# A change to a kernel

A Trainium2 kernel in raw Bass. Each change is traced through the code before it is run; then its result is given, and at the end why.

## The inputs

The reference program's inputs, by name, type and shape:

~~~text
x: float32 [8, 512, 256]
ctx_1024: float32 [8, 512, 256]
mask_BxS2_ff0: float32 [8, 512]
mask_Bx1xS_if1: int32 [8, 1, 512]
g_xattn: float32 [2]
g_ffn: float32 [2]
L0_xattn_Wq: float32 [256, 256]
L0_xattn_bq: float32 [256]
L0_xattn_Wk: float32 [256, 256]
L0_xattn_bk: float32 [256]
L0_xattn_Wv: float32 [256, 256]
L0_xattn_bv: float32 [256]
L0_xattn_Wp: float32 [256, 256]
L0_xattn_bp: float32 [256]
L0_ffn_gate_weight: float32 [32, 256]
L0_ffn_gate_up_proj: float32 [32, 384, 256]
L0_ffn_down_proj: float32 [32, 256, 192]
L1_xattn_Wq: float32 [256, 256]
L1_xattn_bq: float32 [256]
L1_xattn_Wk: float32 [256, 256]
L1_xattn_bk: float32 [256]
L1_xattn_Wv: float32 [256, 256]
L1_xattn_bv: float32 [256]
L1_xattn_Wo: float32 [256, 256]
L1_xattn_bo: float32 [256]
L1_ffn_wg: float32 [256, 8]
L1_ffn_w1: float32 [8, 256, 1024]
L1_ffn_b1: float32 [8, 1024]
L1_ffn_w2: float32 [8, 1024, 256]
L1_ffn_b2: float32 [8, 256]
~~~

## The kernel

This version passes the check below. Parts that the changes do not touch are left out, as marked.

~~~python
from contextlib import ExitStack
import concourse.bass as bass
from concourse import mybir
from concourse.alu_op_type import AluOpType as ALU
F32 = mybir.dt.float32
BF16 = mybir.dt.bfloat16
U32 = mybir.dt.uint32
I32 = mybir.dt.int32
ACT = mybir.ActivationFunctionType
AX = mybir.AxisListType
P = 128
B, S, D = 8, 512, 256
T = B * S
HEADS, DH = 16, 16
NT = S // P
# ... lines 16 to 65 left out
def constants(c, g_xattn, g_ffn, table, rows1, x1, x3):
    nc, ctx = c.nc, c.ctx
    c.ident = sb(c, ctx, "ident", [P, P])
    c.identb = sb(c, ctx, "identb", [P, P], BF16)
    c.before = sb(c, ctx, "before", [P, P], BF16)
    c.onesb = sb(c, ctx, "onesb", [P, P], BF16)
# ... lines 72 to 89 left out
    with ExitStack() as tmp:
# ... lines 91 to 108 left out
        def _(dve):
# ... lines 110 to 113 left out
            dve.memset(c.onesb[:, :], 1.0)
# ... lines 115 to 128 left out
        def _(pool):
# ... lines 130 to 146 left out
            pool.memset(c.ident[:, :], 0.0)
# ... lines 148 to 152 left out
            for m in (c.ident, c.identb):
                pool.affine_select(out=m[:, :], in_=m[:, :], compare_op=ALU.not_equal, fill=1.0,
# ... lines 155 to 164 left out
TRIPS = {
# ... lines 166 to 178 left out
N_HI = SLOTS // P
ONE_HOT_AT = (1, 4, 6, 7, 9, 10, 12, 14, 19, 20, 21, 22, 23, 24, 25, 26)
def whole_banks():
    return {u: ((u // NT, u % NT, 0),) for u in range(STEPS)}
def shared_banks():
    banks = {}
    for h in range(0, HEADS, 2):
        u = NT * h
        banks[u] = ((h, 0, 0), (h, 2, P))
        banks[u + 2] = ((h, 3, 0),)
        banks[u + 3] = ((h, 1, 0), (h + 1, 1, 2 * P))
        banks[u + 5] = ((h + 1, 0, 0), (h + 1, 2, P))
        banks[u + 7] = ((h + 1, 3, 0),)
    return banks
def attention(c, layer, x_in, ctx_in, mask, wq, bq, wk, bk, wv, bv, wp, bp, wroute, x_out, rows,
              qk_dram, mask_dram, tot0=None, token=None):
    nc = c.nc
    causal = layer == 0
    E = E0 if layer == 0 else E1
    CAP = CAP0 if layer == 0 else CAP1
    W = W0 if layer == 0 else W1
    NSEL = 1 if layer == 0 else 2
    NK = K0 if layer == 0 else K1
    NSCAT = NT * NK
    NOWHERE = NOWHERE0 if layer == 0 else NOWHERE1
    N_LINK = 18 if layer == 0 else 16
    ROW_MASK = STACK
    ROW_SHIFT = STACK + 3 if causal else STACK
    ROWS = ROW_SHIFT + 3
    HALF = HEADS // 2
    MAX_BANKS = shared_banks() if causal else whole_banks()
    N_MAX = len(MAX_BANKS)
    MAX_NO = {u: i for i, u in enumerate(sorted(MAX_BANKS))}
    with ExitStack() as ctx:
        t_ = lambda name, shape, dt=F32: sb(c, ctx, f"{name}_{layer}", shape, dt)
        phase_sems = ctx.enter_context(Semaphores(nc))
# ... lines 215 to 221 stand in the diff
        crow = t_("crow", [P, NT, D])
        xn = t_("xn", [P, NT, D])
        xT = t_("xT", [P, NC, S])
        cT = t_("cT", [P, NC, S])
        yT = t_("yT", [P, NC, S])
        onT = t_("onT", [P, NC, S])
        qk = t_("qk", [P, 2, NC, S])
        parts = t_("parts", [P, 2, 3, NC, S], BF16)
        qst = [t_(f"qst{i}", [ROWS, HEADS, S], BF16) for i in range(2)]
        kst = [t_(f"kst{i}", [ROWS, HEADS, S], BF16) for i in range(2)]
        va = [t_(f"va{i}", [P, NT, HEADS, 32]) for i in range(3)]
        pt = t_("pt", [P, 8, S])
        oT = [t_(f"oT{i}", [P, S]) for i in range(2)]
        on = t_("on", [P, NT, D])
        rec4 = t_("rec4", [P, NT, 4])
        nmx = t_("nmx", [P, NT, HEADS])
        m3 = [t_(f"m3_{i}", [P, NT, 3, HALF], BF16) for i in range(2)]
        m3T = [t_(f"m3T{i}", [3 * HALF, S], BF16) for i in range(2)]
        st6, mv = t_("st6", [P, NT, 6]), t_("mv", [P, NT, 2])
        st6b, mvb = t_("st6b", [P, NT, 6]), t_("mvb", [P, NT, 2])
        rstd, rstdb = t_("rstd", [P, NT]), t_("rstdb", [P, NT])
        shift1, shift2, minus1, minus2 = (t_(n, [P, NT]) for n in ("shift1", "shift2", "minus1", "minus2"))
        N_ROW = 2 if layer else 1
        rowb = [t_(f"rowb{i}", [P, NT, W]) for i in range(N_ROW)]
        lgs, ex, rep = t_("lgs", [P, NT, E]), t_("ex", [P, NT, E]), t_("rep", [P, NT, E])
        lmx, rec = t_("lmx", [P, NT]), t_("rec", [P, NT])
        v8, k8 = t_("v8", [P, NT, 8]), t_("k8", [P, NT, 8])
        i8 = t_("i8", [P, NT, 8], U32)
        i8f = t_("i8f", [P, NT, 8])
        sel = t_("sel", [P, NSEL, NT, E], BF16)
        selsum = t_("selsum", [P, NT, E])
        pos, okay = t_("pos", [P, NSEL, NT, E]), t_("okay", [P, NSEL, NT, E])
        base = t_("base", [P, NSEL, E])
        idx = [t_(f"idx{i}", [P, NT, 8], U32) for i in range(2)]
        if layer == 0:
            lo_u, hi_u = t_("lo_u", [P, NT, 8], U32), t_("hi_u", [P, NT, 8], U32)
            lo_f, hi_f = t_("lo_f", [P, NT, 8]), t_("hi_f", [P, NT, 8])
            lo1 = [t_(f"lo1_{i}", [P, 8, P], BF16) for i in range(2)]
            hv = [t_(f"hv{i}", [P, 8, N_HI], BF16) for i in range(2)]
# ... lines 261 to 267 stand in the diff
        mxb = [bank_(f"mxb{i}") for i in range(N_MX)]
# ... lines 269 to 278 stand in the diff
            if layer == 0:
                route_nat = pt[0:E0, 0, 0:D]
                mrow = pt[0:B, 1, 0:S]
                mparts = parts[0:B, 0, 0:3, 0, :]
            else:
                nat = [pt[:, i, 0:NC * D].rearrange("p (c n) -> p c n", c=NC) for i in range(4)]
                mrow_i = kst[1][0:3, :, :].rearrange("p h s -> p (h s)").bitcast(I32)
                mcol_i = xT[0:B * NT, 0, 0:P].bitcast(I32)
                mcol = xT[0:B * NT, 1, 0:P]
            block = tmp.enter_context(nc.Block())
            n_w = 16 * (4 + 1) if layer == 0 else 16 * 4
            n_b = 16 * (5 if layer == 0 else 7)
            @block.sync
            def _(sp):
                for i, (w, s_) in enumerate(((wq, wq_s), (wk, wk_s), (wv, wv_s), (wp, wp_s))):
                    dst = s_[:, :, :] if layer == 0 else nat[i]
                    sp.dma_start(dst, w.rearrange("(c p) n -> p c n", p=P)).then_inc(w_in, 16)
                for b_, s_ in ((bk, bk_s), (bv, bv_s)):
                    sp.dma_start(s_[:, :], b_.rearrange("(c p) -> p c", p=P), allow_slow_non_contiguous=True).then_inc(b_in, 16)
                sp.dma_start(b_f[0], bp.partition_broadcast(3)).then_inc(b_in, 16)
                if layer == 0:
                    sp.dma_start(bq_s[:, :], bq.rearrange("(c p) -> p c", p=P), allow_slow_non_contiguous=True).then_inc(b_in, 16)
                    sp.dma_start(mrow, mask).then_inc(b_in, 16)
                    sp.dma_start(route_nat, wroute).then_inc(w_in, 16)
                else:
                    sp.dma_start(b_f[1], bq.partition_broadcast(3)).then_inc(b_in, 16)
                    sp.dma_start(mrow_i, mask.partition_broadcast(3)).then_inc(b_in, 16)
                    sp.dma_start(mcol_i, mask.rearrange("(n p) -> n p", p=P)).then_inc(b_in, 16)
                    sp.dma_start(wr_s[:, :, :], wroute.rearrange("(c p) e -> p c e", p=P)).then_inc(b_in, 16)
                sp.wait_ge(stack_ones, 1)
                ones = m3T[0][0:3, :].unsqueeze(1).to_broadcast([3, HEADS, S])
                for i in range(2):
                    sp.dma_start(kst[i][ROW_SHIFT:ROW_SHIFT + 3, :, :], ones).then_inc(w_ones, 16)
                    if causal:
                        sp.dma_start(qst[i][ROW_MASK:ROW_MASK + 3, :, :], ones).then_inc(w_ones, 16)
                if layer == 0:
                    sp.wait_ge(m_rdy, 6)
                    sp.dma_start(mask_dram.rearrange("r b s -> b r s"), mparts).then_inc(m_out, 16)
                    sp.wait_ge(m_out, 16)
                sp.wait_ge(w_ones, 64 if causal else 32)
            @block.tensor
            def _(pe):
                pe.wait_ge(w_in, n_w)
                if layer == 0:
                    for cc in range(NC):
                        last = pe.transpose(work[0][:, cc * E0:(cc + 1) * E0], route_nat[:, cc * P:(cc + 1) * P], c.ident[0:E0, 0:E0])
                    last.then_inc(w_t, 1)
                else:
                    for m, bank in enumerate((work[0], work[1], mxb[0], mxb[1])):
                        for co in range(NC):
                            for ci in range(NC):
                                last = pe.transpose(bank[:, ci * D + co * P:ci * D + (co + 1) * P],
                                                    nat[m][:, co, ci * P:(ci + 1) * P], c.ident[:, :])
                        last.then_inc(w_t, 1)
                    pe.wait_ge(m_t, 2)
                    pe.transpose(stb[0][:, 0:B * NT], mcol, c.ident[0:B * NT, 0:B * NT]).then_inc(w_t, 1)
                pe.wait_ge(bv_rdy, 2)
                for ci in range(NC):
                    last = pe.matmul(ob[0:3, 0:D], bv3[:, ci, :], wp_s[:, ci, :], start=ci == 0, stop=ci == NC - 1)
                last.then_inc(bv_out, 1)
            @block.vector
            def _(dve):
                dve.memset(m3T[0][:, :], 1.0).then_inc(stack_ones, 1)
# ... lines 342 to 350 stand in the diff
                    for r in range(3):
                        dve.wait_ge(m_rdy, 1 + 2 * r)
                        dve.tensor_copy(mparts[:, r, :], mrow).then_inc(m_rdy, 1)
                        if r < 2:
                            dve.wait_ge(m_rdy, 2 + 2 * r)
                            dve.tensor_tensor(mrow, mrow, mparts[:, r, :], ALU.subtract).then_inc(m_rdy, 1)
                    dve.wait_ge(w_in, n_w)
                    dve.tensor_scalar(wp_s[:, :, :], wp_s[:, :, :], c.gates[:, 0:1], None, ALU.mult).then_inc(bv_rdy, 1)
                    dve.wait_ge(w_t, 1)
# ... lines 360 to 366 stand in the diff
                    dve.wait_ge(w_t, 4)
                    dve.tensor_scalar(wp_s[:, :, :], mxb[1][:, :].rearrange("p (c n) -> p c n", c=NC),
                                      c.gates[:, 1:2], None, ALU.mult).then_inc(bv_rdy, 1)
                    dve.wait_ge(w_t, 5)
                    dve.tensor_copy(maskc[:, :], stb[0][:, 0:B * NT]).then_inc(w_put, 1)
                n = [0]
                def chain(ins):
                    n[0] += 1
                    ins.then_inc(b_chain, 1)
                    dve.wait_ge(b_chain, n[0])
                def three(dst, src):
                    for r in range(3):
# ... lines 379 to 388 stand in the diff
                dve.wait_ge(bv_out, 1)
                chain(dve.tensor_tensor(b_f[0], b_f[0], ob[0:3, 0:D], ALU.add))
                three(bp3, b_f[0])
        names = ("x_in", "c_in", "res_in", "parts_out", "x_out", "scat0", "scat1", "shift_in0", "shift_in1",
                 "max_full", "max_free", "st_full", "st_free", "pt_free", "ob_evac",
                 "nchain", "stat_rdy", "pchain", "rstd_rdy", "xn_rdy", "hi_q", "hi_k", "rest_q", "rest_k", "mid_q", "mid_k",
                 "lo_q", "lo_k", "mchain0", "mchain1", "ochain", "nchain2", "stat2_rdy", "pchain2", "rstd2_rdy", "row_rdy",
                 "rchain", "lg_rdy", "ex_rdy", "sel_rdy", "idx_rdy", "mrdy", "gate_rdy", "row_out",
                 "hchain", "lo_rdy", "lchain")
        s = {n: sem(n) for n in names}
        full = {kind: sem(f"{kind}_full") for kind in PER_ITEM}
        evac = {kind: sem(f"{kind}_evac") for kind in PER_ITEM}
        stack_in = [[sem(f"stack_in{i}_{g}") for g in range(GROUPS)] for i in range(2)]
        N_STACK = 16 * (13 if causal else 12)
        block = ctx.enter_context(nc.Block())
        ITERATIONS = range(-3, B + 2)
        def item(it, k):
            return it + k if 0 <= it + k < B else None
        def bank_of(kind, t):
            return work[BANK[kind, t]]
        def rows_of(b):
            return slice(b * S, (b + 1) * S)
        def q_from(kt):
            return kt * P if causal else 0
        def k_to(qt):
            return (qt + 1) * P if causal else S
        @block.sync
        def _(sp):
            def load_x(n):
                wait(sp, s["xn_rdy"], n)
                sp.dma_start(xin[:, :, :], x_in[rows_of(n), :].rearrange("(t p) d -> p t d", p=P)).then_inc(s["x_in"], 16)
            def load_ctx(n):
                wait(sp, full["c"], 2 * n)
                sp.dma_start(crow[:, :, :], ctx_in[rows_of(n), :].rearrange("(t p) d -> p t d", p=P)).then_inc(s["c_in"], 16)
            def load_residual(b):
                wait(sp, s["x_out"], 16 * b)
                wait(sp, s["row_rdy"], b)
# ... lines 426 to 433 left out
            def stack(n, g):
# ... lines 435 to 437 left out
                for side, dst, terms in ((0, qst, Q_TERM), (1, kst, K_TERM)):
                    for r, term in enumerate(terms):
                        sp.dma_start(dst[par][DH * r:DH * r + DH, 4 * g:4 * g + 4, :],
                                     qk_dram[par][side, term].rearrange("(h d) s -> d h s", d=DH)[:, 4 * g:4 * g + 4, :]).then_inc(stack_in[par][g], 16)
                if causal:
                    sp.dma_start(kst[par][ROW_MASK:ROW_MASK + 3, 4 * g:4 * g + 4, :],
                                 mask_dram[:, n:n + 1, :].to_broadcast([3, 4, S])).then_inc(stack_in[par][g], 16)
# ... lines 445 to 459 left out
            for it in ITERATIONS:
# ... lines 461 to 465 left out
                if nn is not None and nn + 1 < B:
                    load_ctx(nn + 1)
                if n3 is not None and n3 + 1 < B:
# ... lines 469 to 484 left out
                if layer == 0 and cur is not None:
                    for dst in c.spares[cur::B]:
                        sp.dma_start(dst, c.blank[0:dst.shape[0], 0:dst.shape[1]]).then_inc(c.empty0, 16)
            sp.wait_ge(s["x_out"], 16 * B)
            if layer == 0:
                sp.wait_ge(s["row_out"], 16 * B)
                sp.wait_ge(c.empty0, 16 * len(c.spares))
        @block.tensor
        def _(pe):
# ... lines 494 to 500 left out
            def trip(kind, b, t, part):
                out = bank_of(kind, t)
                if part == 0:
                    bank_free(kind, b, t)
                if kind == "x" or kind == "c":
                    if t == 0:
                        if kind == "x":
                            pe.wait_ge(s["xn_rdy"], b + 1)
                        else:
                            pe.wait_ge(s["c_in"], 16 * (b + 1))
                    src = xn if kind == "x" else crow
                    for i in range(NT):
                        done = pe.transpose(out[:, i * P:(i + 1) * P], src[:, i, t * P:(t + 1) * P], c.ident[:, :])
                elif kind == "q":
                    if t == 0 and part == 0:
                        pe.wait_ge(evac["x"], 2 * b + 2)
                    done = pe.matmul(out[:, :], wq_s[:, part, t * P:(t + 1) * P], xT[:, part, :],
                                     start=part == 0, stop=part == 1 and not layer)
                    if layer and part == 1:
                        done = pe.matmul(out[:, :], bq3[:, t * P:(t + 1) * P], mask3[:, b * S:(b + 1) * S], start=False, stop=True)
                elif kind == "k":
                    if t == 0 and part == 0:
                        pe.wait_ge(evac["c"], 2 * b + 2)
                    done = pe.matmul(out[:, :], wk_s[:, part, t * P:(t + 1) * P], cT[:, part, :], start=part == 0, stop=part == 1)
                elif kind == "v":
                    tt = 2 * t + part
                    for ci in range(NC):
                        done = pe.matmul(out[:, part * D:(part + 1) * D], cT[:, ci, tt * P:(tt + 1) * P], wv_s[:, ci, :],
                                         start=ci == 0, stop=ci == NC - 1)
                elif kind == "o":
                    pe.wait_ge(s["ob_evac"], 4 * b + t + 1)
                    for i in range(NT):
                        done = pe.transpose(out[:, i * P:(i + 1) * P], oT[t % 2][:, i * P:(i + 1) * P], c.ident[:, :])
                elif kind == "n":
                    if t == 0:
                        pe.wait_ge(evac["o"], 4 * b + 4)
                    for i in range(NT):
                        done = pe.transpose(out[:, i * P:(i + 1) * P], on[:, i, t * P:(t + 1) * P], c.ident[:, :])
                elif kind == "p":
                    if t == 0 and part == 0:
                        pe.wait_ge(evac["n"], 2 * b + 2)
                    tt = 2 * t + part
# ... lines 543 to 549 stand in the diff
                    for i in range(NT):
                        done = pe.transpose(out[:, i * P:(i + 1) * P], rowb[b % N_ROW][:, i, t * P:(t + 1) * P], c.ident[:, :])
                elif kind == "lg":
                    pe.wait_ge(evac["y"], 2 * b + 2)
                    for i in range(NT):
                        for ci in range(NC):
                            done = pe.matmul(out[:, i * E:(i + 1) * E], yT[:, ci, i * P:(i + 1) * P], wr_s[:, ci, :],
                                             start=ci == 0, stop=ci == NC - 1)
                elif kind == "rank":
                    pe.wait_ge(s["sel_rdy"], b + 1)
                    for k in range(NSEL):
                        for i in range(NT + 1):
                            o = (k * (NT + 1) + i) * E
                            if i < NT:
                                done = pe.matmul(out[:, o:o + E], c.before[:, :], sel[:, k, i, :], start=True, stop=i == 0)
                            for ii in range(i):
                                done = pe.matmul(out[:, o:o + E], c.onesb[:, :], sel[:, k, ii, :],
                                                 start=i == NT and ii == 0, stop=ii == i - 1)
                elif kind == "list":
                    pe.wait_ge(s["lo_rdy"], 4 * b + part + 1)
                    for k in range(8):
                        done = pe.matmul(out[:, N_HI * part:N_HI * (part + 1)], lo1[part % 2][:, k, :], hv[part % 2][:, k, :],
                                         start=k == 0, stop=k == 7)
                else:
                    pe.wait_ge(s["mrdy"], 2 * b + t + 1)
                    for qt in range(NT):
                        done = pe.matmul(out[0:3 * HALF, qt * P:(qt + 1) * P],
                                         m3[t][:, qt, :, :].rearrange("p r h -> p (r h)"), c.identb[:, :], start=True, stop=True)
                if part == 1 or kind not in TWO_PARTS:
                    done.then_inc(full[kind], 1)
            def maxima(n, u):
                par = n % 2
                rows_used = STACK + 3 if causal else STACK
                if u % 16 == 0:
                    pe.wait_ge(stack_in[par][u // 16], N_STACK * (n // 2 + 1))
                if u not in MAX_BANKS:
                    return
# ... lines 587 to 595 left out
            def scores(b, u):
# ... lines 597 to 602 left out
                last = pe.matmul(out[:, q0:S], kst[par][0:ROWS, h, kt * P:(kt + 1) * P],
                                 qst[par][0:ROWS, h, q0:S], start=True, stop=not causal)
# ... lines 605 to 607 left out
            def values(b, g, kt):
# ... lines 609 to 614 left out
                for j in range(4):
                    last = pe.matmul(ob[32 * j:32 * j + 32, q0:S], va[b % 3][:, kt, 4 * g + j, :],
                                     pt[:, 4 * (kt % 2) + j, q0:S], start=kt == 0, stop=kt == NT - 1,
                                     tile_position=(0, 32 * j))
                last.then_inc(s["pt_free"], 1)
            for it in ITERATIONS:
                prev, cur, nxt = (item(it, k) for k in range(-1, 2))
                for u in range(STEPS):
# ... lines 623 to 630 left out
                    if u in TRIPS:
                        kind, k, t, part, _ = TRIPS[u]
                        if item(it, k) is not None and (kind != "list" or layer == 0):
                            trip(kind, item(it, k), t, part)
        @block.scalar
        def _(act):
            def exps(b, u):
# ... lines 638 to 641 left out
                act.activation(pt[:, u % 8, q_from(kt):S], stb[(STEPS * b + u) % N_ST][:, q_from(kt):S], ACT.Exp, scale=SCALE).then_inc(s["st_free"], 1)
# ... lines 643 to 646 left out
            def evacuate(kind, b, t):
# ... lines 648 to 666 left out
                else:
# ... lines 668 to 670 left out
                    if layer and side == 0:
                        hi = act.activation(parts[:, 0, 0, t, :], src[:, :], ACT.Copy)
                        done = act.activation(qk[:, 0, t, :], src[:, :], ACT.Copy)
                    else:
                        bias = (bq_s, bk_s)[side][:, t:t + 1]
                        hi = act.activation(parts[:, side, 0, t, :], src[:, :], ACT.Identity, bias=bias)
                        done = act.activation(qk[:, side, t, :], src[:, :], ACT.Identity, bias=bias)
                    if t == 1:
                        hi.then_inc(s["hi_" + kind], 1)
                    done.then_inc(evac[kind], 1)
# ... lines 681 to 711 left out
            for it in ITERATIONS:
                prev, cur, nxt, nn, n3 = (item(it, k) for k in range(-1, 4))
                for u in range(STEPS):
# ... lines 715 to 734 left out
                    if u in TRIPS:
                        kind, k, t, part, _ = TRIPS[u]
                        ours = kind in ("x", "c", "n", "y") or kind in ("q", "k", "v") and part == 1
# ... lines 738 to 740 left out
        def _(dve):
# ... lines 742 to 745 left out
            def norm1_mean(n):
# ... lines 747 to 751 left out
                dve.tensor_scalar(minus1[:, :], mv[:, :, 0], -1.0, None, ALU.mult).then_inc(s["stat_rdy"], 1)
# ... lines 753 to 779 left out
            def normalise(b, g):
# ... lines 781 to 786 left out
                dve.tensor_tensor(on[:, :, 4 * DH * g:4 * DH * (g + 1)].rearrange("p t (j d) -> p t j d", j=4), src[:, :, :, 0:DH],
                                  rec4[:, :, :].unsqueeze(3).to_broadcast([P, NT, 4, DH]), ALU.mult).then_inc(evac["o"], 1)
            def add_residual(b, t):
# ... lines 790 to 792 left out
                dve.tensor_tensor(xres[:, 2 * t:2 * t + 2, :], bank_of("p", t)[:, :].rearrange("p (t d) -> p t d", t=2),
                                  xres[:, 2 * t:2 * t + 2, :], ALU.add).then_inc(evac["p"], 1)
# ... lines 795 to 797 left out
            def norm2_mean(b):
# ... lines 799 to 803 left out
                dve.tensor_scalar(minus2[:, :], mvb[:, :, 0], -1.0, None, ALU.mult).then_inc(s["stat2_rdy"], 1)
            bc = lambda ap: ap.unsqueeze(2).to_broadcast([P, NT, E])
            def route(b, link):
# ... lines 807 to 823 left out
                elif link == 3:
                    if layer == 0:
                        dve.tensor_reduce(rec[:, :], v8[:, :, :], AX.X, ALU.add)
                        for i in range(NT):
                            last = dve.match_replace(rep[:, i, :], v8[:, i, :], ex[:, i, :], -1.0)
                    else:
                        dve.tensor_tensor(rec[:, :], v8[:, :, 0], v8[:, :, 1], ALU.add)
# ... lines 831 to 844 left out
                elif link == 6:
                    dve.sem_inc(s["sel_rdy"], 1)
                    last = dve.reciprocal(rec[:, :], rec[:, :])
                    if layer:
                        last = dve.tensor_tensor(selsum[:, :, :], sel[:, 0, :, :], sel[:, 1, :, :], ALU.add)
                elif link == 7:
                    last = dve.tensor_tensor(ex[:, :, :], ex[:, :, :], selsum[:, :, :], ALU.mult)
                elif link == 8:
                    if layer:
                        dve.tensor_scalar(rowb[b % N_ROW][:, :, D:D + 1], c.tok0[:, :].unsqueeze(2), float(S * b), None, ALU.add)
                    dve.tensor_tensor(rowb[b % N_ROW][:, :, W - E:W], ex[:, :, :], bc(rec[:, :]), ALU.mult).then_inc(s["gate_rdy"], 1)
                    dve.sem_inc(s["rchain"], 1)
                    return
                elif link == 9:
                    dve.wait_ge(full["rank"], b + 1)
                    for k in range(NSEL):
                        last = dve.tensor_tensor(pos[:, k, :, :], got[:, k, 0:NT, :],
                                                 base[:, k, :].unsqueeze(1).to_broadcast([P, NT, E]), ALU.add)
                elif link == 10:
                    dve.tensor_tensor(base[:, :, :], got[:, :, NT, :], base[:, :, :], ALU.add).then_inc(evac["rank"], 1)
# ... lines 865 to 869 left out
                elif link == 12:
                    last = dve.tensor_tensor(pos[:, :, :, :], pos[:, :, :, :], okay[:, :, :, :], ALU.mult)
                elif link == 13:
                    last = dve.tensor_tensor(pos[:, :, :, :], pos[:, :, :, :], sel[:, :, :, :], ALU.mult)
# ... lines 874 to 880 left out
                elif link == 15 and layer:
                    wait(dve, s[f"scat{b % 2}"], 16 * NSCAT * (b // 2))
                    dve.tensor_scalar(idx[b % 2][:, :, 0:NK], k8[:, :, 0:NK], -1.0, NOWHERE, ALU.mult, ALU.add).then_inc(s["idx_rdy"], 1)
                    dve.sem_inc(s["rchain"], 1)
                    return
                elif link == 15:
                    last = dve.tensor_scalar(idx[0][:, :, :], k8[:, :, :], -1.0, NOWHERE, ALU.mult, ALU.add)
# ... lines 888 to 896 left out
            def one_hot(b, t, piece):
# ... lines 898 to 907 left out
                else:
                    dve.wait_ge(s["hchain"], 4 * b + t + 1)
                    dve.tensor_scalar(hv[t % 2][:, :, :], hv[t % 2][:, :, :], c.tok1[:, 0:1], None, ALU.mult).then_inc(s["lo_rdy"], 1)
            def enlist(b):
# ... lines 912 to 914 left out
                if b:
                    dve.tensor_scalar(part_[:, :, :], got, 0.0, float(S * b), ALU.is_gt, ALU.mult)
                dve.tensor_tensor(listed[:, :, :], got, listed[:, :, :], ALU.add).then_inc(evac["list"], 1)
                dve.wait_ge(evac["list"], b + 1)
                if b:
                    dve.tensor_tensor(listed[:, :, :], listed[:, :, :], part_[:, :, :], ALU.add).then_inc(s["lchain"], 1)
                else:
                    dve.sem_inc(s["lchain"], 1)
            for it in ITERATIONS:
                done, prev, cur, nxt, nn, n3 = (item(it, k) for k in range(-2, 4))
                for u in range(STEPS):
                    if nxt is not None and u in MAX_BANKS:
                        maxima(nxt, u)
                    if layer == 0 and done is not None:
                        if u in ONE_HOT_AT:
                            one_hot(done, ONE_HOT_AT.index(u) // 4, ONE_HOT_AT.index(u) % 4)
                        if u == 29:
                            enlist(done)
# ... lines 933 to 965 left out
            if token is not None:
                dve.wait_ge(s["lchain"], B)
                dve.scalar_tensor_tensor(out=part_[:, :, :], in0=listed[:, :, :], scalar=0.0, in1=c.tile_no[:, :].rearrange("p (t h) -> p t h", t=NT),
                                         op0=ALU.is_gt, op1=ALU.mult).then_inc(s["lchain"], 1)
                dve.wait_ge(s["lchain"], B + 1)
                dve.tensor_tensor(listed[:, :, :], listed[:, :, :], part_[:, :, :], ALU.add).then_inc(s["lchain"], 1)
                dve.wait_ge(s["lchain"], B + 2)
                dve.tensor_reduce(found[:, :], listed[:, :, :].rearrange("p t h -> p h t"), AX.X, ALU.add).then_inc(s["lchain"], 1)
                dve.wait_ge(s["lchain"], B + 3)
                dve.scalar_tensor_tensor(out=missing[:, :], in0=found[:, :], scalar=0.0, in1=c.spare1[:, :],
                                         op0=ALU.is_equal, op1=ALU.mult).then_inc(s["lchain"], 1)
                dve.wait_ge(s["lchain"], B + 4)
                dve.scalar_tensor_tensor(out=token[:, :], in0=found[:, :], scalar=-1.0, in1=missing[:, :],
                                         op0=ALU.add, op1=ALU.add).then_inc(s["lchain"], 1)
            if tot0 is not None:
                dve.wait_ge(evac["rank"], B)
                dve.tensor_copy(tot0[:, :], base[:, 0, :]).then_inc(s["ochain"], 1)
        @block.gpsimd
        def _(pool):
            def norm1(n):
# ... lines 986 to 988 left out
                pool.tensor_scalar(rstd[:, :], mv[:, :, 1], EPS, None, ALU.add).then_inc(s["pchain"], 1)
# ... lines 990 to 992 left out
                if layer:
                    pool.tensor_tensor(rstd[:, :], rstd[:, :], maskc[:, n * NT:(n + 1) * NT], ALU.mult).then_inc(s["pchain"], 1)
                    pool.wait_ge(s["pchain"], at + 3)
                pool.tensor_tensor(shift1[:, :], minus1[:, :], rstd[:, :], ALU.mult).then_inc(s["rstd_rdy"], 1)
# ... lines 997 to 1007 left out
            def norm2(b):
                pool.wait_ge(s["stat2_rdy"], b + 1)
                pool.tensor_scalar(rstdb[:, :], mvb[:, :, 1], EPS, None, ALU.add).then_inc(s["pchain2"], 1)
# ... lines 1011 to 1013 left out
                pool.tensor_tensor(shift2[:, :], minus2[:, :], rstdb[:, :], ALU.mult).then_inc(s["rstd2_rdy"], 1)
# ... lines 1015 to 1020 left out
            for it in ITERATIONS:
                done, prev, nn, n3 = item(it, -2), item(it, -1), item(it, 2), item(it, 3)
                for u in range(STEPS):
                    if layer and done is not None and u in (0, 16, 18, 24):
                        quarter = (0, 16, 18, 24).index(u)
                        scatter(done, NSCAT // 4 * quarter, NSCAT // 4 * (quarter + 1))
# ... lines 1027 to 1038 left out
            if layer:
                for par in range(2):
                    pool.wait_ge(s[f"scat{par}"], 16 * NSCAT * (B // 2))
def experts0(c, table, gate_up, down, x, token):
    nc = c.nc
    FR = F0 - P
    assert 2 * FR == P
    TILES = CAP0 // P
    N_ROW, AHEAD = 6, 4
    with ExitStack() as ctx:
        t_ = lambda name, shape, dt=F32: sb(c, ctx, f"e0_{name}", shape, dt)
# ... lines 1050 to 1062 left out
        dnT = some(3, "dnT", [P, 2, D])
# ... lines 1064 to 1066 left out
        bank = [ctx.enter_context(nc.psum_tensor(f"e0_bank{i}", [P, 512], F32)) for i in range(7)]
        x_b, gu_b, dn_b, g_b, u_b, y_b = bank[0], bank[1:3], bank[3], bank[4], bank[5], bank[6]
        block = ctx.enter_context(nc.Block())
        @block.sync
        def _(sp):
            for e in range(E0):
                wait(sp, s["dn_full"], e - 1)
                par = e % 2
                for p0, n_p, q, f in ((0, P, 0, 0), (0, P, 1, F0), (0, FR, 2, F0 + P), (FR, FR, 2, P)):
                    sp.dma_start(gu_nat[par][p0:p0 + n_p, q, :], gate_up[e, f:f + n_p, :]).then_inc(weights_in[par], 16)
                sp.dma_start(dn_nat[par][:, :, :], down[e].rearrange("(c p) f -> p c f", p=P)).then_inc(weights_in[par], 16)
        @block.tensor
        def _(pe):
            def turn(e):
                par = e % 2
                pe.wait_ge(rows_in[e % N_ROW], 16 * TILES * (e // N_ROW + 1))
                wait(pe, s["x_evac"], e)
                for cc in range(NC):
                    for i in range(TILES):
                        last = pe.transpose(x_b[:, cc * CAP0 + i * P:cc * CAP0 + (i + 1) * P],
                                            row[e % N_ROW][:, i, cc * P:(cc + 1) * P], c.ident[:, :])
                last.then_inc(s["x_full"], 1)
                pe.wait_ge(weights_in[par], 80 * (e // 2 + 1))
                for cc in range(NC):
                    wait(pe, s[("gu0_evac", "gu1_evac")[cc]], e)
                    for q in range(3):
                        last = pe.transpose(gu_b[cc][:, q * P:(q + 1) * P], gu_nat[par][:, q, cc * P:(cc + 1) * P], c.ident[:, :])
                    last.then_inc(s["gu_full"], 1)
                wait(pe, s["dn_evac"], e)
                for f, n_f in ((0, P), (1, FR)):
                    for cc in range(NC):
                        last = pe.transpose(dn_b[0:n_f, f * D + cc * P:f * D + (cc + 1) * P],
                                            dn_nat[par][:, cc, f * P:f * P + n_f], c.ident[:, :])
                last.then_inc(s["dn_full"], 1)
            def up(e):
                par = e % 2
                pe.wait_ge(s["x_evac"], e + 1)
                pe.wait_ge(s["gu0_evac"], e + 1)
                pe.wait_ge(s["gu1_evac"], e + 1)
                wait(pe, s["h_done"], e)
                for q, out in ((0, g_b[:, 0:CAP0]), (2, g_b[:, CAP0:2 * CAP0]), (1, u_b[:, 0:CAP0])):
                    for ci in range(NC):
                        last = pe.matmul(out, guT[par][:, ci, q, :], xT[par][:, ci, :], start=ci == 0, stop=ci == NC - 1)
                    if q > 0:
                        last.then_inc(s["up_full"], 1)
            def down_(e):
                pe.wait_ge(s["h_done"], e + 1)
# ... lines 1114 to 1121 stand in the diff
            for e in range(E0):
                up(e)
                if e + 1 < E0:
                    turn(e + 1)
                if e > 0:
                    down_(e - 1)
            down_(E0 - 1)
        @block.scalar
        def _(act):
            def evac(e):
                act.wait_ge(s["gu_full"], 2 * e + 1)
                wait(act, s["up_full"], 2 * (e - 1))
                act.activation(guT[e % 2][:, 0, :, :].rearrange("p q f -> p (q f)"), gu_b[0][:, 0:3 * P], ACT.Copy).then_inc(s["gu0_evac"], 1)
                act.wait_ge(s["dn_full"], e + 1)
                wait(act, s["y_full"], e - 2)
                act.activation(dnT[e % 3][:, 0, :], dn_b[:, 0:D], ACT.Copy)
                act.activation(dnT[e % 3][0:FR, 1, :], dn_b[0:FR, D:2 * D], ACT.Copy).then_inc(s["dn_evac"], 1)
            evac(0)
            for e in range(E0):
                act.wait_ge(s["up_full"], 2 * e + 1)
                act.activation(sg[:, 0, :], g_b[:, 0:CAP0], ACT.Silu)
                act.activation(sg[0:FR, 1, :], g_b[FR:P, CAP0:2 * CAP0], ACT.Silu).then_inc(s["silu_done"], 1)
                if e + 1 < E0:
                    evac(e + 1)
        @block.vector
        def _(dve):
            def evac(e):
                dve.wait_ge(s["x_full"], e + 1)
                wait(dve, s["up_full"], 2 * (e - 1))
                dve.tensor_copy(xT[e % 2][:, :, :].rearrange("p c s -> p (c s)"), x_b[:, :]).then_inc(s["x_evac"], 1)
                dve.wait_ge(s["gu_full"], 2 * e + 2)
                dve.tensor_copy(guT[e % 2][:, 1, :, :].rearrange("p q f -> p (q f)"), gu_b[1][:, 0:3 * P]).then_inc(s["gu1_evac"], 1)
            def hidden(e):
                dve.wait_ge(s["silu_done"], e + 1)
                dve.wait_ge(s["up_full"], 2 * e + 2)
                wait(dve, s["y_full"], e - 1)
                dve.tensor_tensor(h[e % 2][:, 0, :], u_b[:, 0:CAP0], sg[:, 0, :], ALU.mult)
                dve.tensor_tensor(h[e % 2][0:FR, 1, :], g_b[0:FR, CAP0:2 * CAP0], sg[0:FR, 1, :], ALU.mult).then_inc(s["h_done"], 1)
            def result(e):
                dve.wait_ge(s["y_full"], e + 1)
                wait(dve, added[(e - 3) % 2], 16 * TILES * ((e - 3) // 2 + 1))
                for i in range(TILES):
# ... lines 1164 to 1169 stand in the diff
                    evac(e + 1)
                hidden(e)
                if e > 0:
                    result(e - 1)
            result(E0 - 1)
        @block.gpsimd
        def _(pool):
            def gather(e):
                wait(pool, s["y_done"], e - N_ROW + 1)
                wait(pool, s["x_full"], e - N_ROW + 1)
                for i in range(TILES):
                    pool.indirect_dma_start(row[e % N_ROW][:, i, :], None, table,
                                            bass.IndirectOffsetOnAxis(token[:, TILES * e + i:TILES * e + i + 1], 0),
                                            bounds_check=T + CAP0 - 1, oob_is_err=True).then_inc(rows_in[e % N_ROW], 16)
            def add(e):
                if e > 0:
                    pool.wait_ge(added[(e - 1) % 2], 16 * TILES * ((e - 1) // 2 + 1))
                pool.wait_ge(s["y_done"], e + 1)
                for i in range(TILES):
                    pool.indirect_dma_start(x, bass.IndirectOffsetOnAxis(token[:, TILES * e + i:TILES * e + i + 1], 0), y[e % 3][:, i, :], None,
                                            bounds_check=T + SPARE - 1, oob_is_err=True, compute_op=ALU.add).then_inc(added[e % 2], 16)
            for e in range(AHEAD):
                gather(e)
            for e in range(E0):
                if e + AHEAD < E0:
                    gather(e + AHEAD)
                add(e)
            for i in range(2):
                pool.wait_ge(added[i], 16 * TILES * (E0 // 2))
def experts1(c, rows, w1, b1, w2, b2, x, tot0, out):
    nc = c.nc
    TILES, HC = CAP1 // P, F1 // P
    HALF = CAP1 // 2
    with ExitStack() as ctx:
        t_ = lambda name, shape, dt=F32: sb(c, ctx, f"e1_{name}", shape, dt)
        two = lambda name, shape, dt=F32: [t_(f"{name}{i}", shape, dt) for i in range(2)]
# ... lines 1206 to 1249 left out
        def _(pe):
            def turn(n, k):
# ... lines 1252 to 1255 left out
                for i in range(4):
                    last = pe.transpose(xb[:, i * P:(i + 1) * P], row[par][:, 4 * hf + i, cc * P:(cc + 1) * P], c.ident[:, :])
# ... lines 1258 to 1322 left out
        def _(dve):
            full = tot0[:, :].unsqueeze(2).to_broadcast([P, E1, TILES])
            dve.tensor_tensor(late[:, :, :], c.slot_in[:, :, :], full, ALU.is_ge).then_inc(s["ichain"], 1)
            dve.tensor_scalar(gfl[:, :, :], full, -1.0, float(SLOTS), ALU.mult, ALU.add).then_inc(s["ichain"], 1)
            dve.wait_ge(s["ichain"], 2)
            dve.tensor_tensor(gfl[:, :, :], gfl[:, :, :], late[:, :, :], ALU.mult).then_inc(s["ichain"], 1)
            dve.wait_ge(s["ichain"], 3)
            dve.tensor_tensor(gidx[:, :, :], gfl[:, :, :], c.slot_at[:, :, :], ALU.add).then_inc(s["ichain"], 1)
# ... lines 1331 to 1340 left out
            def gates(n):
# ... lines 1342 to 1346 left out
                dve.tensor_scalar(wcol[par][:, :].unsqueeze(2), row[par][:, :, bass.ds(e + (D + 1), 1)],
                                  c.gates[:, 3:4], None, ALU.mult).then_inc(s["picked"], 1)
            def hidden(b, blk, ks):
# ... lines 1350 to 1352 left out
                for k in ks:
                    q = 8 * blk + k
                    dve.wait_ge(s["h_full"], at(16, b, q + 1))
                    dve.tensor_scalar(h[blk][:, k, :], hb[q % 4][:, :], b1_e[par][:, k:k + 1], 0.0, ALU.add, ALU.max).then_inc(s["dve_h"], 1)
            def result(b, blk):
# ... lines 1358 to 1361 left out
                for t in range(2):
# ... lines 1363 to 1365 left out
                    dve.tensor_tensor(ys, yb[t][:, :].rearrange("p (t d) -> p t d", t=2),
                                      b2_s[:, bass.ds(e, 1), :].to_broadcast([P, 2, D]), ALU.add).then_inc(s["y_evac"], 1)
                    dve.wait_ge(s["y_evac"], at(4, b, trip + 1))
                    for i in (2 * trip, 2 * trip + 1):
                        dve.tensor_scalar(y[par][:, i, :], y[par][:, i, :], wcol[par][:, i:i + 1], None, ALU.mult).then_inc(s["y_done"], 1)
# ... lines 1371 to 1385 left out
        def _(pool):
# ... lines 1387 to 1394 left out
            def add(b):
                par = b[1]
                wait_apart(pool, s["added"], at(16 * TILES, b, 0), s["passed"])
                for i in range(TILES):
                    wait_apart(pool, s["y_done"], at(TILES, b, i + 1), s["passed"])
                    pool.indirect_dma_start(x, bass.IndirectOffsetOnAxis(token[par][:, i:i + 1], 0), y[par][:, i, :], None,
                                            bounds_check=T + SPARE - 1, oob_is_err=True, compute_op=ALU.add).then_inc(s["added"], 16)
            def iteration(cur, nxt):
                if nxt:
                    gather(nxt)
                add(cur)
            pipeline(pool, E1, gather, iteration)
            pool.wait_ge(s["added"], 16 * TILES * E1)
def program(nc, a, out):
    with ExitStack() as ctx:
# ... lines 1410 to 1415 left out
        qk_dram = [dram(f"qk_parts{i}", (2, 3, D, S), BF16) for i in range(2)]
        mask_dram = dram("mask_parts", (3, B, S), BF16)
# ... lines 1418 to 1432 left out
def kernel(**inputs):
# ... lines 1434 to 1442 left out
    out = nc.dram_tensor("out_x", (B, S, D), F32, kind="ExternalOutput").ap()
# ... lines 1444 to 1446 left out
~~~

## The check

Each version is built for the chip and then run in the instruction-level simulator with its race detector on. The run must end, and the outputs must be finite and agree with the reference within bounds. A version can fail by a data race, a semaphore race, a deadlock, NaN or inf, wrong values, a read of memory that it has not written, or a refusal by the build. The simulator fills memory that was never written with NaN and refuses most reads of bytes that still belong to an earlier tile.

## Change 1, to the kernel above

~~~diff
--- before.py
+++ after.py
@@ -215,7 +215,7 @@
         sem = lambda n: phase_sems(f"{n}_{layer}")
         wq_s, wk_s, wv_s, wp_s = (t_(n, [P, NC, D]) for n in ("wq", "wk", "wv", "wp"))
         bq_s, bk_s, bv_s = (t_(n, [P, NC]) for n in ("bq", "bk", "bv"))
-        bp3, bq3 = t_("bp3", [3, D], BF16), t_("bq3", [3, D], BF16)
+        bp3, bq3 = t_("bp3", [P, D], BF16), t_("bq3", [P, D], BF16)
         wr_s = t_("wr", [P, NC, E])
         xin = t_("xin", [P, NT, D])
         xres = t_("xres", [P, NT, D])
@@ -261,7 +261,7 @@
             listed, part_ = t_("listed", [P, NT, N_HI]), t_("part_", [P, NT, N_HI])
             found, missing = t_("found", [P, N_HI]), t_("missing", [P, N_HI])
         if layer:
-            mask3 = t_("mask3", [3, B * S], BF16)
+            mask3 = t_("mask3", [P, B * S], BF16)
             maskc = t_("maskc", [P, B * NT])
         bank_ = lambda n: ctx.enter_context(nc.psum_tensor(f"{n}_{layer}", [P, 512], F32))
         work = [bank_(f"work{i}") for i in range(N_BANK)]
@@ -269,10 +269,10 @@
         stb = [bank_(f"stb{i}") for i in range(N_ST)]
         ob = bank_("ob")
         with ExitStack() as tmp:
-            w_in, b_in, stack_ones, w_t, w_put, w_ones, bv_rdy, bv_out, w_chain, b_chain, m_out, m_t, m_rdy = (
+            w_in, b_in, stack_ones, w_t, w_put, w_ones, bv_rdy, bv_out, w_chain, b_chain, m_out, m_t, m_rdy, zeroed = (
                 tmp.enter_context(nc.semaphore(f"{n}_{layer}")) for n in
                 ("w_in", "b_in", "stack_ones", "w_t", "w_put", "w_ones", "bv_rdy", "bv_out", "w_chain", "b_chain", "m_out",
-                 "m_t", "m_rdy"))
+                 "m_t", "m_rdy", "zeroed"))
             bv3 = pt[:, 7, 0:NC * 3].rearrange("p (c r) -> p c r", c=NC)
             b_f = [pt[0:3, 6, 0:D], pt[0:3, 6, D:2 * D]]
             b_h = [parts[0:3, 1, r, 0, 0:D] for r in range(3)]
@@ -342,9 +342,14 @@
                 for i in range(3):
                     dve.memset(va[i][:, :, :, :], 1.0)
                 dve.memset(base[:, :, :], 0.0)
+                if layer:
+                    dve.memset(bq3[:, :], 0.0)
+                    dve.memset(mask3[:, :], 0.0)
+                dve.memset(bp3[:, :], 0.0).then_inc(zeroed, 1)
                 if layer == 0:
                     dve.memset(listed[:, :, :], 0.0)
                 dve.wait_ge(b_in, n_b)
+                dve.wait_ge(zeroed, 1)
                 dve.tensor_copy(bv3, bv_s[:, :].unsqueeze(2).to_broadcast([P, NC, 3])).then_inc(bv_rdy, 1)
                 if layer == 0:
                     dve.tensor_scalar(mrow, mrow, 1.0 / SCALE, None, ALU.mult).then_inc(m_rdy, 1)
@@ -360,7 +365,7 @@
                     dve.tensor_copy(wr_s[:, :, :], work[0][:, 0:NC * E0].rearrange("p (c e) -> p c e", c=NC)).then_inc(w_put, 1)
                 else:
                     dve.tensor_scalar(mcol, mcol_i, 0.0, None, ALU.not_equal).then_inc(m_t, 1)
-                    dve.tensor_scalar(mask3[:, :], mrow_i, 0.0, None, ALU.not_equal).then_inc(m_t, 1)
+                    dve.tensor_scalar(mask3[0:3, :], mrow_i, 0.0, None, ALU.not_equal).then_inc(m_t, 1)
                     for n, (s_, bank) in enumerate(((wq_s, work[0]), (wk_s, work[1]), (wv_s, mxb[0]))):
                         dve.wait_ge(w_t, n + 1)
                         dve.tensor_copy(s_[:, :, :], bank[:, :].rearrange("p (c n) -> p c n", c=NC))
@@ -379,10 +384,10 @@
                         chain(dve.tensor_copy(b_h[r], src))
                         if r < 2:
                             chain(dve.tensor_tensor(src, src, b_h[r], ALU.subtract))
-                    chain(dve.tensor_scalar(dst[:, :], b_h[0], c.ident[0:3, 0:1], None, ALU.mult))
+                    chain(dve.tensor_scalar(dst[0:3, :], b_h[0], c.ident[0:3, 0:1], None, ALU.mult))
                     for r in (1, 2):
-                        chain(dve.scalar_tensor_tensor(out=dst[:, :], in0=b_h[r], scalar=c.ident[0:3, r:r + 1],
-                                                       in1=dst[:, :], op0=ALU.mult, op1=ALU.add))
+                        chain(dve.scalar_tensor_tensor(out=dst[0:3, :], in0=b_h[r], scalar=c.ident[0:3, r:r + 1],
+                                                       in1=dst[0:3, :], op0=ALU.mult, op1=ALU.add))
                 if layer:
                     three(bq3, b_f[1])
                 chain(dve.tensor_scalar(b_f[0], b_f[0], c.gates[0:3, layer:layer + 1], None, ALU.mult))
@@ -543,7 +548,7 @@
                     for ci in range(NC):
                         pe.matmul(out[:, part * D:(part + 1) * D], onT[:, ci, tt * P:(tt + 1) * P], wp_s[:, ci, :],
                                   start=ci == 0, stop=False)
-                    done = pe.matmul(out[:, part * D:(part + 1) * D], c.onesb[0:3, :], bp3[:, :], start=False, stop=True)
+                    done = pe.matmul(out[:, part * D:(part + 1) * D], c.onesb[:, :], bp3[:, :], start=False, stop=True)
                 elif kind == "y":
                     if t == 0:
                         pe.wait_ge(s["row_rdy"], b + 1)
@@ -1114,8 +1119,8 @@
                 pe.wait_ge(s["dn_evac"], e + 1)
                 wait(pe, s["y_done"], e)
                 for i in range(TILES):
-                    for f, n_f in ((0, P), (1, FR)):
-                        last = pe.matmul(y_b[:, i * D:(i + 1) * D], h[e % 2][0:n_f, f, i * P:(i + 1) * P], dnT[e % 3][0:n_f, f, :],
+                    for f in range(2):
+                        last = pe.matmul(y_b[:, i * D:(i + 1) * D], h[e % 2][:, f, i * P:(i + 1) * P], dnT[e % 3][:, f, :],
                                          start=f == 0, stop=f == 1)
                 last.then_inc(s["y_full"], 1)
             turn(0)
@@ -1164,6 +1169,8 @@
                     last = dve.tensor_scalar(y[e % 3][:, i, :], y_b[:, i * D:(i + 1) * D], row[e % N_ROW][:, i, D + e:D + e + 1],
                                              c.gates[:, 2:3], ALU.mult, ALU.mult)
                 last.then_inc(s["y_done"], 1)
+            for tile in (*h, *dnT):
+                dve.memset(tile[FR:P, 1, :], 0.0)
             evac(0)
             for e in range(E0):
                 if e + 1 < E0:
~~~

### Trace

1. The diff, hunk by hunk.
 - 215: `bp3`, `bq3` go from `[3, D]` to `[P, D]`, BF16.
 - 261: `mask3` (layer 1 only) goes from `[3, B * S]` to `[P, B * S]`, BF16.
 - 269: one more temporary semaphore, `zeroed`.
 - 342: DVE memsets of `bq3`, `mask3` (layer 1) and `bp3` (both layers); the last increments `zeroed`, and DVE waits for 1.
 - 360: the mask write is narrowed to `mask3[0:3, :]`.
 - 379: the writes in `three` are narrowed to `dst[0:3, :]`.
 - 543: the bias matmul of kind "p" uses `c.onesb[:, :]` and all of `bp3`.
 - 1114: `down_` contracts over 128 partitions for f = 0 and f = 1.
 - 1164: DVE memsets rows FR:P of plane 1 in every `h` and `dnT` before `evac(0)`.

2. Names and shapes. The semaphore tuple now has 14 targets ending in `zeroed`, and the generator yields 14 names ending in `"zeroed"`, so the unpacking matches. These semaphores belong to `tmp`, which closes before `s = {n: sem(n) for n in names}` takes over forty. One more in the smaller set does not raise the larger phase's count. `zeroed` is incremented once per layer under its own name and waited only by DVE, so no second increment can meet that wait.

3. Space. Per partition, `bp3` and `bq3` are 256 × 2 = 512 bytes each and `mask3` is 4096 × 2 = 8192 bytes. A tile with 3 partitions already reserves its bytes on all 128, so nothing grows.

4. Who writes the 128 rows of `bp3` before PE reads them? In layer 0 the DVE order is the `va` memsets, the `base` memset, the `bp3` memset with `zeroed` += 1, the `listed` memset, `wait_ge(b_in, n_b)`, `wait_ge(zeroed, 1)`. Later `three(bp3, b_f[0])` writes `dst[0:3, :]` by a multiply and two multiply-adds, each chained through `b_chain`. The overlapping writes on rows 0 to 2 therefore come after the memset has completed. Rows 3 to 127 hold 0.0. PE reads `bp3` only in the second `nc.Block()`, after the setup block has closed, and the last chained write has been waited for on DVE. Every row has a writer.

5. Layer 1: `bq3` and `mask3`. The order is memset `bq3`, memset `mask3`, memset `bp3` with the increment. Only the third carries `zeroed`; does that cover the first two? The Trainium skill's PSUM page describes VectorE's queue as strict FIFO, and its VectorE page says that the next op does not start until the pipe is empty, while warning that this alone does not make same-engine data visible. Here the visibility point is the semaphore of the last memset, which starts after the earlier two have drained. That increment therefore stands behind all three, and the wait comes before the first narrow write. `mask3[0:3, :]` is written with `m_t` += 1, and PE waits for `m_t` at 2. Input `mrow_i` is `kst[1][0:3]` as int32: 16 × 512 BF16 = 8192 elements, or 4096 words per row, matching 8 × 512. The shapes agree.

6. Is `bq3` unwritten in layer 0 and still read? Its printed matmul stands under `if layer and part == 1:`, so layer 0 never reads it. In layer 1 rows 3 to 127 of both operands are zero, and the added products are 0 × 0. The stationary operand is `[128, 128]`, the moving operand `[128, 512]`, and the output fills one bank of 512 fp32. `start=False, stop=True` is unchanged, after the part-0 and part-1 matmuls of the same group. The sum is the same.

7. Kind "p". `c.onesb` is `[P, P]` and `dve.memset(c.onesb[:, :], 1.0)` covers all of it. The product is 1 × `bp3` summed over 128 rows: three real rows and 125 zeros. Its output is `[128, 256]` at `part * D`, the same columns that the preceding `wp_s` matmuls accumulate into. Nothing in the flags moved.

8. `experts0`, values. 2 × FR = 128, so FR = 64. `hidden` writes `h[..][0:64, 1, :]`, ACT writes `dnT[..][0:64, 1, :]`, and the full-height matmul for f = 1 now also reads rows 64 to 127. The memset `tile[FR:P, 1, :]` puts 0.0 there in both `h` tiles and all three `dnT` tiles. Both halves are needed, since 0 × NaN would be NaN; `(*h, *dnT)` covers both. `dnT` is printed as `[P, 2, D]`. The allocation of `h` is left out, but `h[e % 2][:, 0, :]` takes `u_b[:, 0:CAP0]` of 128 partitions, so its tile has 128 rows. No later printed write touches rows 64 to 127 of plane 1, so the zeros last through every rotation.

9. `experts0`, order to PE. The memsets carry no increment; what orders them before `down_`? For e = 0: DVE runs five memsets, `evac(0)`, `evac(1)`, then `hidden(0)`, whose last instruction raises `h_done` to 1. `down_(0)` begins with `pe.wait_ge(s["h_done"], 1)`. DVE is FIFO, so that completion comes after all five memsets. For e = 1 the wait is 2, and for the final expert E0; each is later on the same queue. The `dnT` memsets are covered by the same wait, even though `dn_evac` comes from ACT. `dnT[2]`, first read in `down_(2)`, needs `h_done` 3. Every read is behind its zeros.

10. Can ACT's first write of `dnT[0]` race with the memset? Its `evac(0)` may run before or beside it. ACT writes `[0:128, plane 0]` and `[0:64, plane 1]`; DVE writes `[64:128, plane 1]`. The partitions or the bytes are disjoint in each pair, so the order does not matter. `hidden` likewise writes disjoint rows of `h`. The memset starts at partition 64 with 64 rows in SBUF, a single-operand DVE write, so no input pair starts in different quadrants.

11. Reuse of `dnT` and `h`. ACT's `wait(act, s["y_full"], e - 2)` holds `dnT[e % 3]` until `down_(e - 3)` is done, and DVE's `wait(dve, s["y_full"], e - 1)` holds `h[e % 2]` until `down_(e - 2)` is done. The wider reads end with the same matmul that increments `y_full`, so they are inside those waits. No wait was removed and the memsets wait on nothing, so no new cycle arises.

12. Weighing. The riskiest new access is PE's read of `dnT[..][64:128, 1, :]`, zeroed by DVE but otherwise announced by ACT's `dn_evac`; `pe.wait_ge(s["h_done"], e + 1)` closes it. The next is rows 3 to 127 of `mask3`, closed by the memset and the end of the setup block. No fault follows from the printed lines, so the forecast is that the version passes.

Verdict before the run: it passes the check (chance of passing: 92 in 100).

### Result

The version passed the check. It also gave the right result on a Trainium2 chip.

## Why change 1 passed

A near version failed with a data race:

~~~text
RaceCondition: Single-core race (core 0)
WRITE(mask3_1) without proper synchronization with prior op WRITE(mask3_1) which is DVE instruction #1400, but this WRITE is only synchronized with DVE instructions through #1392.
Prior Instruction I-12809 : DVE Memset out=[dt.uint32@mask3_1_set:[[2048, 128], [1, 2048]]] mode=Const constant=0 
[cut]
~~~

From that version to this one:

~~~diff
--- before.py
+++ after.py
@@ -270,8 +270,8 @@
         ob = bank_("ob")
         with ExitStack() as tmp:
-            w_in, b_in, stack_ones, w_t, w_put, w_ones, bv_rdy, bv_out, w_chain, b_chain, m_out, m_t, m_rdy = (
+            w_in, b_in, stack_ones, w_t, w_put, w_ones, bv_rdy, bv_out, w_chain, b_chain, m_out, m_t, m_rdy, zeroed = (
                 tmp.enter_context(nc.semaphore(f"{n}_{layer}")) for n in
                 ("w_in", "b_in", "stack_ones", "w_t", "w_put", "w_ones", "bv_rdy", "bv_out", "w_chain", "b_chain", "m_out",
-                 "m_t", "m_rdy"))
+                 "m_t", "m_rdy", "zeroed"))
             bv3 = pt[:, 7, 0:NC * 3].rearrange("p (c r) -> p c r", c=NC)
             b_f = [pt[0:3, 6, 0:D], pt[0:3, 6, D:2 * D]]
@@ -343,11 +343,12 @@
                     dve.memset(va[i][:, :, :, :], 1.0)
                 dve.memset(base[:, :, :], 0.0)
-                dve.memset(bp3[:, :], 0.0)
                 if layer:
                     dve.memset(bq3[:, :], 0.0)
                     dve.memset(mask3[:, :], 0.0)
+                dve.memset(bp3[:, :], 0.0).then_inc(zeroed, 1)
                 if layer == 0:
                     dve.memset(listed[:, :, :], 0.0)
                 dve.wait_ge(b_in, n_b)
+                dve.wait_ge(zeroed, 1)
                 dve.tensor_copy(bv3, bv_s[:, :].unsqueeze(2).to_broadcast([P, NC, 3])).then_inc(bv_rdy, 1)
                 if layer == 0:
~~~

The place most easily broken is the zeroing of `mask3` and its rewrite by the same engine. In layer 1 DVE memsets all 128 rows of `mask3`, then writes `mask3[0:3, :]` from `mrow_i`. Both touch rows 0 to 2, and the race detector does not take program order on DVE as ordering the two writes; the Trainium skill's VectorE page says the drain between ops is not a data-visibility fence.

`dve.memset(bp3[:, :], 0.0).then_inc(zeroed, 1)`, issued after the `bq3` and `mask3` memsets, and `dve.wait_ge(zeroed, 1)` before the first rewrite keep it right.

The near version had the same memsets, with the one of `bp3` first and no increment or wait. Its message names a WRITE of `mask3_1` against the prior DVE Memset, instruction #1400, while the later write was synchronized only with DVE instructions through #1392. The later write is likely the `mask3` tensor_scalar. The rule comes from the message: two overlapping writes on DVE need a wait or an explicit drain between them. That the last memset's increment covers the two before it is shown by this version's pass.

In `experts0` the zeros share no bytes with the writes of `hidden` or the ACT copies, and PE reads them behind `h_done`.

The trace in hindsight. The forecast was right. Step 5 decided it: it asked whether one increment on the third memset covers the first two and placed the wait before the narrow write; steps 4, 8 and 9 closed the other new reads. The result settles step 5's doubt about `zeroed` and step 9's about unsignalled memsets behind `h_done`.

Step 5's "which starts after the earlier two have drained" claims too much: the VectorE page adds that a next op that is not held starts earlier. Its conclusion, that the one increment covers all three memsets, stands by the in-order queue and the pass. 

Step 2's view of the semaphore count and step 8's of the shape of `h` rested on left-out lines; the pass bears both out.

To carry over. When a buffer is zeroed whole and then partly rewritten by the same engine, check that a wait on a semaphore raised by that memset or a later one, or an explicit drain, stands before the first overlapping write, since queue order alone is reported as a race.
